# A change to a kernel

A Trainium2 kernel in raw Bass. Each change is traced through the code before it is run; then its result is given, and at the end why.

## The inputs

From the reference program:

~~~python
kernel_name = 'mk_flamingo_gated_d1_seqx_r4_5f5b74'
~~~

The reference program's inputs, by name, type and shape:

~~~text
x: float32 [4, 512, 512]
ctx_2048: float32 [4, 1024, 512]
g_xattn: float32 [1]
g_ffn: float32 [1]
L0_xattn_Wq: float32 [512, 512]
L0_xattn_bq: float32 [512]
L0_xattn_Wkv: float32 [512, 1024]
L0_xattn_bkv: float32 [1024]
L0_xattn_Wp: float32 [512, 512]
L0_xattn_bp: float32 [512]
L0_ffn_w1: float32 [2048, 512]
L0_ffn_b1: float32 [2048]
L0_ffn_ln_g: float32 [2048]
L0_ffn_ln_b: float32 [2048]
L0_ffn_w2: float32 [512, 2048]
L0_ffn_b2: float32 [512]
~~~

## The kernel

This version passes the check below. Parts that the changes do not touch are left out, as marked.

~~~python
from contextlib import ExitStack
import numpy as np
import concourse.bass as bass
from concourse import mybir
F32 = mybir.dt.float32
BF16 = mybir.dt.bfloat16
FP16 = mybir.dt.float16
U16 = mybir.dt.uint16
U8 = mybir.dt.uint8
ALU = mybir.AluOpType
ACT = mybir.ActivationFunctionType
AX_X = mybir.AxisListType.X
RADD = bass.bass_isa.ReduceOp.add
P = 128
C = 512
CT = C // P
H = 16
D = C // H
ROWS = 4 * 512
KEYS = 4 * 1024
QT = ROWS // P
KT = KEYS // P
INNER = 2048
IT = INNER // P
EPS = 1e-5
QK_SCALE = float(np.float32(1.0) / np.float32(np.sqrt(D)))
ROUND = 1.5 * 2.0 ** 23
# ... lines 28 to 35 stand in the diff
    return bass.ds(start, size)
def after(eng, sem, value):
    if not isinstance(value, int) or value > 0:
        eng.wait_ge(sem, value)
def pipelined(eng, total, unroll, lag, step):
    for g in range(total + lag):
        step(g, g % unroll)
def live(g, total):
    return not isinstance(g, int) or 0 <= g < total
def unit_head(g):
    return g >> 4
def heads(ap):
    return ap.rearrange("p (h d) -> p h d", d=D)
def part(parts, a):
    return parts[:, a * CT:(a + 1) * CT, :].rearrange("p k c -> p (k c)")
def per_head(ap):
    return ap.unsqueeze(2).to_broadcast([P, H, D])
class Core:
    def __init__(self, nc, stack, stage):
        self.nc, self.stack, self.stage = nc, stack, stage
    def sb(self, name, shape, dt):
        return self.stack.enter_context(self.nc.sbuf_tensor(f"{self.stage}_{name}", shape, dt))
    def ps(self, name, shape, dt):
        return self.stack.enter_context(self.nc.psum_tensor(f"{self.stage}_{name}", shape, dt))
    def sem(self, name):
        return self.stack.enter_context(self.nc.semaphore(f"{self.stage}_{name}"))
def keep_alloc(c):
    return {
        "ident32": c.sb("ident32", [P, P], F32),
        "identb": c.sb("identb", [P, P], BF16),
# ... lines 66 to 68 left out
        "nsq": c.sb("nsq", [P, UNITS], F32),
# ... lines 70 to 74 left out
def project_queries(nc, t, kept, next_loads):
    with ExitStack() as stack:
# ... lines 77 to 84 left out
        scaled = [c.sb(f"scaled{i}", [P, C], F32) for i in range(2)]
# ... lines 86 to 88 left out
        sq = c.sb("sq", [P, UNITS], F32)
# ... lines 90 to 99 left out
        ps_in = [c.ps(f"ps_in{i}", [P, CT, P], F32) for i in range(2)]
        ps_q = [c.ps(f"ps_q{i}", [P, C], F32) for i in range(2)]
        ps_t = [c.ps(f"ps_t{i}", [P, CT, P], BF16) for i in range(2)]
# ... lines 103 to 108 left out
        const = c.sem("const")
# ... lines 110 to 136 left out
        with nc.Block() as block:
            @block.sync
            def _(sp):
# ... lines 140 to 157 left out
                for buffer, source, sem in next_loads:
                    sp.dma_start(buffer, source).then_inc(sem, 16)
# ... lines 160 to 163 left out
            def _(pe):
                pe.wait_ge(const, 1)
                def step(g, s):
                    if live(g - 1, QT):
# ... lines 168 to 170 left out
                        for k in range(CT):
                            last = pe.transpose(ps_in[r][:, k, :], norm[r][:, k * P:(k + 1) * P], kept["ident32"][:, :])
                        last.then_inc(x_turned, 1)
                    if live(g - 2, QT):
# ... lines 175 to 178 left out
                        for k in range(CT):
                            last = pe.matmul(ps_q[s][:, :], inT[s][:, k, :], wq[:, k, :], start=(k == 0), stop=(k == CT - 1))
                        last.then_inc(q_ready, 1)
                    if live(g - 5, QT):
# ... lines 183 to 185 left out
                        for k in range(CT):
                            last = pe.transpose(ps_t[r][:, k, :], q_int[r][:, k * P:(k + 1) * P], kept["identb"][:, :])
                        last.then_inc(q_turned, 1)
                pipelined(pe, QT, 2, 7, step)
            @block.scalar
            def _(act):
                act.dma_start(wq[:, :, :], t["L0_xattn_Wq"].rearrange("(k p) n -> p k n", p=P)).then_inc(q_weights_in, 16)
                act.dma_start(bq[:, :], t["L0_xattn_bq"].partition_broadcast(P)).then_inc(q_weights_in, 16)
                act.wait_ge(const, 2)
                def step(g, s):
                    if live(g, QT):
                        after(act, var_ready, g + 1)
                        after(act, xn_ready, g - 1)
                        act.activation(sd[:, s:s + 1], mv[:, s, 1:2], ACT.Sqrt, bias=eps[:, 0:1]).then_inc(sd_ready, 1)
                    if live(g - 1, QT):
# ... lines 201 to 203 left out
                        act.copy(inT[r][:, :, :], ps_in[r][:, :, :]).then_inc(x_kept, 1)
                    if live(g - W_LAG, QT):
# ... lines 206 to 208 left out
                        for w in range(2):
                            act.activation(w_abs[w][:, :], w_in[w][n % 2][:, :], ACT.Abs,
                                           accum_out=sums[:, w, n:n + 1]).then_inc(w_summed, 1)
                    if live(g - 6, QT):
                        after(act, q_turned, g - 5)
                        act.copy(q_stage[:, :, ds((g - 6) * P, P)], ps_t[s][:, 0:CT, :]).then_inc(q_kept, 1)
                pipelined(act, QT, 2, 7, step)
            @block.gpsimd
            def _(pool):
# ... lines 218 to 222 left out
                pool.tensor_copy(kept["identb"][:, :], kept["ident32"][:, :])
# ... lines 224 to 229 left out
            def _(dve):
# ... lines 231 to 282 left out
                dve.tensor_scalar(kept["nsq"][:, :], sq[:, :], -1.0, None, ALU.mult)
# ... lines 284 to 289 left out
IN_BUFS = 4
# ... lines 291 to 296 left out
def project_keys_values(nc, t, kept, wkv, bkv, weights_in, ctx_in, ctx_loaded, w_in, w_loaded, k_first, q_first):
    with ExitStack() as stack:
        c = Core(nc, stack, "kv")
        BLOCKS = 3 * CT // 2
# ... lines 301 to 324 left out
        v_ready = c.sem("v_ready")
# ... lines 326 to 342 left out
        UNROLL = 8
        NPER = 9
        K_STORES, V_STORES = 4, 4
        with nc.Block() as block:
            @block.sync
            def _(sp):
                def step(g, s):
# ... lines 350 to 359 left out
                    if g == KT + 3:
                        for j in range(V_STORES):
                            store_values(KT // GRP - 1, j)
                    if s % 2 and live(g - 4, KT):
                        cols, slot = ds((g - 5) * P, 2 * P), (s - 4) % 4 // 2
                        after(sp, parts_kept, 2 * (g - 3))
                        for a in range(3):
                            sp.dma_start(k_first[a * D:(a + 1) * D, cols],
                                         k_stage[slot][0:D, a * CT, :]).then_inc(k_stored[slot], 16)
                        sp.dma_start(t["k_parts"][:, :, cols].rearrange("n p r -> p n r"),
                                     k_stage[slot][:, :, :]).then_inc(k_stored[slot], 16)
                def store_values(i, j):
                    part = slice(j * H // V_STORES, (j + 1) * H // V_STORES)
                    sp.wait_ge(v_biased, (i + 1) * GRP)
                    sp.dma_start(t["v_raws"][part, :, i * GRP * D:(i + 1) * GRP * D].rearrange("h p k -> p h k"),
                                 v_stage[i % 2][:, part, :, :].rearrange("p h k d -> p h (k d)")).then_inc(v_stored[i % 2], 16)
                for a in range(3):
                    sp.dma_start(q_first[a * D:(a + 1) * D, :], t["q_ints"][0, :, :]).then_inc(q_loaded, 16)
                for g in range(KT + 6):
                    step(g, g % UNROLL)
                for i in range(2):
                    sp.wait_ge(k_stored[i], 16 * K_STORES * KT // 4)
                    sp.wait_ge(v_stored[i], 16 * V_STORES * KT // GRP // 2)
                sp.wait_ge(q_loaded, 48)
            @block.tensor
            def _(pe):
                pe.wait_ge(weights_in, 32)
                def step(g, s):
                    if live(g, KT):
                        pe.wait_ge(ctx_loaded[g % IN_BUFS], 16 * (g // IN_BUFS + 1))
                        after(pe, ctx_kept, g - 1)
                        for k in range(CT):
                            last = pe.transpose(ps_in[s % 2][:, k, :], ctx_in[g % IN_BUFS][:, k * P:(k + 1) * P], kept["ident32"][:, :])
                        last.then_inc(ctx_turned, 1)
                    if live(g - 2, KT):
                        after(pe, tern_ready, g - 1)
                        after(pe, w_kept, g - 3)
                        for k in range(CT):
                            last = pe.transpose(ps_w[s % 2][:, k, :], tern[s % 2][:, k * P:(k + 1) * P], kept["identb"][:, :])
                        last.then_inc(w_turned, 1)
                    if live(g - 1, KT):
# ... lines 401 to 403 left out
                        for k in range(CT):
                            last = pe.matmul(ps_v[:, :], inT[r][:, k, :], wkv[:, k, C:2 * C], start=(k == 0), stop=(k == CT - 1))
                        last.then_inc(v_ready, 1)
                        after(pe, kv_math, NPER * (g - 2) + 3 if live(g - 2, KT) else 0)
                        for k in range(CT):
                            last = pe.matmul(ps_k[:, :], inT[r][:, k, :], wkv[:, k, 0:C], start=(k == 0), stop=(k == CT - 1))
                        last.then_inc(k_ready, 1)
                    if live(g - 3, KT):
                        r = (s - 3) % 2
                        after(pe, parts_ready, g - 2)
                        for half in range(2):
                            after(pe, parts_kept, 2 * (g - 4) + half + 1 if live(g - 4, KT) else 0)
                            for n in range(BLOCKS):
                                last = pe.transpose(ps_t[half][:, n, :], parts[r][:, half * BLOCKS + n, :], kept["identb"][:, :])
                            last.then_inc(parts_turned, 1)
                    if g == KT:
                        pe.wait_ge(v_mag, 1)
                        for k in range(CT):
                            last = pe.transpose(ps_v[:, k * P:(k + 1) * P], v_max[:, k * P:(k + 1) * P], kept["ident32"][:, :])
                        last.then_inc(mag_turned, 1)
                for g in range(KT + 5):
                    step(g, g % UNROLL)
                pe.wait_ge(v_math, 4)
                for row, bank in ((2, ps_v), (1, ps_k)):
                    for k in range(CT):
                        last = pe.transpose(bank[:, k * P:(k + 1) * P], v_col[:, row, k:k + 1].to_broadcast([P, P]), kept["ident32"][:, :])
                last.then_inc(scales_turned, 1)
            @block.scalar
            def _(act):
                def step(g, s):
                    if live(g, KT):
                        after(act, ctx_turned, g + 1)
                        after(act, k_ready, g - 1)
                        act.copy(inT[s % 2][:, :, :], ps_in[s % 2][:, :, :]).then_inc(ctx_kept, 1)
                    if live(g - 4, KT):
                        r = (s - 4) % 4
                        if r % 2 == 0 and live(g - 8, KT):
                            after(act, k_stored[r // 2], K_STORES * (4 * (g - r) - 16))
                        for half in range(2):
                            after(act, parts_turned, 2 * (g - 4) + half + 1)
                            act.copy(k_stage[r // 2][:, half * BLOCKS:(half + 1) * BLOCKS, (r % 2) * P:(r % 2 + 1) * P],
                                     ps_t[half][:, :, :]).then_inc(parts_kept, 1)
                    if live(g - 2, KT):
                        r = (s - 2) % UNROLL
                        after(act, w_turned, g - 1)
                        if r % 2:
                            act.copy(kept["w2T"][:, r // 2 * CT:(r // 2 + 1) * CT, ds((g - 2 - r) * (P // UNROLL), P)],
                                     ps_w[s % 2][:, :, :]).then_inc(w_kept, 1)
                        else:
                            act.copy(kept["w1T"][:, :, ds((g - 2) * (P // 2), P)], ps_w[s % 2][:, :, :]).then_inc(w_kept, 1)
                    if live(g - 2, KT):
                        r = (s - 2) % 2
                        after(act, kv_math, NPER * (g - 1))
                        after(act, parts_turned, 2 * (g - 3) if live(g - 3, KT) else 0)
                        act.copy(part(parts[r], 0), kq[r][:, :]).then_inc(hi_ready, 1)
                        after(act, rest_ready, g - 1)
                        act.copy(part(parts[r], 1), rest[r][:, :]).then_inc(mid_ready, 1)
                for g in range(KT + 5):
                    step(g, g % UNROLL)
            @block.gpsimd
            def _(pool):
                def step(g, s):
                    if live(g - 2, KT):
# ... lines 467 to 472 left out
                for g in range(KT + 5):
                    step(g, g % UNROLL)
            @block.vector
            def _(dve):
# ... lines 477 to 480 left out
                def step(g, s):
                    if live(g - 1, KT):
                        r = (s - 1) % 2
                        scale = kept["w_scale"][:, r:r + 1]
                        n = (g - 1) % IN_BUFS
                        dve.wait_ge(w_loaded[n], 16 * ((g - 1) // IN_BUFS + 1))
                        dve.tensor_scalar(w_in[n][:, :], w_in[n][:, :], scale, ROUND, ALU.mult, ALU.add).then_inc(w_math, 1)
# ... lines 488 to 490 left out
                        after(dve, v_ready, g)
# ... lines 492 to 494 left out
                        dve.tensor_tensor(v_tile, heads(ps_v[:, :]), heads(bkv[:, C:2 * C]), ALU.add).then_inc(v_biased, 1)
                        dve.wait_ge(w_math, 2 * g - 1)
                        dve.tensor_scalar(w_in[n][:, :], w_in[n][:, :], -ROUND, -1.0, ALU.add, ALU.max).then_inc(w_math, 1)
                        dve.wait_ge(v_biased, g)
                        dve.tensor_tensor(heads(v_max[:, :]), v_tile, heads(v_max[:, :]), ALU.max).then_inc(kv_math, 1)
                        dve.scalar_tensor_tensor(heads(v_low[:, :]), v_tile, -1.0, heads(v_low[:, :]), ALU.mult, ALU.max).then_inc(kv_math, 1)
# ... lines 501 to 503 left out
                        if isinstance(g, int) and g == KT:
# ... lines 505 to 507 left out
                        dve.tensor_tensor(raw[r][:, :], ps_k[:, :], bkv[:, 0:C], ALU.add).then_inc(kv_math, 1)
# ... lines 509 to 512 left out
                        dve.tensor_scalar(small[:, 1, :], small[:, 0, :], 1.0 / 127.0, 1e-8, ALU.mult, ALU.max).then_inc(kv_math, 1)
                        dve.wait_ge(kv_math, done + 5)
                        dve.reciprocal(small[:, 2, :], small[:, 1, :]).then_inc(kv_math, 1)
                        dve.wait_ge(kv_math, done + 6)
                        dve.tensor_tensor(heads(norm[r][:, :]), heads(raw[r][:, :]), per_head(small[:, 2, :]), ALU.mult).then_inc(kv_math, 1)
                        dve.wait_ge(kv_math, done + 7)
                        dve.tensor_scalar(norm[r][:, :], norm[r][:, :], ROUND, -ROUND, ALU.add, ALU.add).then_inc(kv_math, 1)
                        dve.wait_ge(kv_math, done + 8)
                        after(dve, parts_ready, g - 2)
                        dve.tensor_tensor(heads(kq[r][:, :]), heads(norm[r][:, :]), per_head(small[:, 1, :]), ALU.mult).then_inc(kv_math, 1)
                for g in range(KT + 5):
                    step(g, g % UNROLL)
                dve.wait_ge(mag_turned, 1)
                dve.tensor_reduce(v_col[:, 0, :], ps_v[:, :].rearrange("p (k q) -> p k q", q=P), AX_X, ALU.max).then_inc(v_math, 1)
                dve.wait_ge(v_math, 2)
                dve.tensor_scalar(v_col[:, 1, :], v_col[:, 0, :], 1.0 / 127.0, 1e-8, ALU.mult, ALU.max).then_inc(v_math, 1)
                dve.wait_ge(v_math, 3)
                dve.reciprocal(v_col[:, 2, :], v_col[:, 1, :]).then_inc(v_math, 1)
                dve.wait_ge(scales_turned, 1)
                dve.tensor_copy(kept["v_inv"][:, :], ps_v[:, :])
                dve.tensor_copy(kept["sv"][:, :], ps_k[:, :])
def attend(nc, t, kept, o_sum, den, k_first, q_first):
    with ExitStack() as stack:
# ... lines 536 to 558 stand in the diff
        scaled_ready = c.sem("scaled_ready")
        v_scaled = c.sem("v_scaled")
        v_upped = c.sem("v_upped")
# ... lines 562 to 569 stand in the diff
        LOAD_UNITS, PER_PART, FIRST_PIECE = 8, 4, 5
# ... lines 571 to 579 stand in the diff
                def load_piece(h, i):
                    slot = h % 2
                    k, first = h // (P // D), h % (P // D) * D
                    for n in range(3 * PER_PART * i // LOAD_UNITS, 3 * PER_PART * (i + 1) // LOAD_UNITS):
                        a, cols = n // PER_PART, slice(n % PER_PART * KEYS // PER_PART, (n % PER_PART + 1) * KEYS // PER_PART)
                        sp.dma_start(k_head[slot][a * D:(a + 1) * D, cols],
                                     t["k_parts"][a * CT + k, first:first + D, cols]).then_inc(kq_loaded[slot], 16)
                    if i in Q_WITH:
                        part = Q_WITH.index(i)
                        sp.dma_start(q_head[slot][part * D:(part + 1) * D, :], t["q_ints"][h, :, :]).then_inc(kq_loaded[slot], 16)
                    if i in V_WITH:
                        load_values(h, V_WITH.index(i))
                def load_values(h, half):
                    cols = slice(half * KT * D // 2, (half + 1) * KT * D // 2)
                    if half == 0:
                        after(sp, v_ready, h)
                    sp.dma_start(v_raw[:, cols], t["v_raws"][h, :, cols]).then_inc(v_loaded, 16)
# ... lines 597 to 606 stand in the diff
                            after(sp, pv_ready, (h - 1) * QT)
# ... lines 608 to 654 stand in the diff
                    u = g % S_BUFS
                    pool.wait_ge(scaled_ready, (g + 1) * NCH)
                    after(pool, row_ready, g)
# ... lines 658 to 686 stand in the diff
                    act.wait_ge(v_scaled, h + 1)
                    act.activation(v_raw[:, :], v_raw[:, :], ACT.Copy, bias=ROUND).then_inc(v_upped, 1)
# ... lines 689 to 696 stand in the diff
                    if live(g - O_LAG, UNITS):
# ... lines 698 to 712 stand in the diff
        GRP = 4
        wp = c.sb("wp", [P, CT, C], F32)
        bp = c.sb("bp", [P, C], F32)
        gate = c.sb("gate", [P, 1], F32)
        gate_tanh = c.sb("gate_tanh", [P, 1], F32)
        eps_sq = c.sb("eps_sq", [P, 1], F32)
        p_step = c.sb("p_step", [P, 2, UNITS], F32)
        x_in = [c.sb(f"x_in{i}", [P, C], F32) for i in range(GRP)]
        scaled = [c.sb(f"scaled{i}", [P, C], F32) for i in range(2)]
        out = [c.sb(f"out{i}", [P, C], F32) for i in range(2)]
        outT = [c.sb(f"outT{i}", [P, CT, P], F32) for i in range(2)]
        biased = [c.sb(f"biased{i}", [P, C], F32) for i in range(2)]
        centred = [c.sb(f"centred{i}", [P, C], F32) for i in range(GRP)]
        upped = [c.sb(f"upped{i}", [P, C], FP16) for i in range(GRP)]
        squares = [c.sb(f"squares{i}", [P, C], BF16) for i in range(2)]
        row_sum = c.sb("row_sum", [P, GRP], F32)
        mean = c.sb("mean", [P, GRP], F32)
        dev = c.sb("dev", [P, GRP], F32)
        row = c.sb("row", [P, 6, GRP], F32)
        sd = c.sb("sd", [P, GRP], F32)
        ps_in = [c.ps(f"ps_in{i}", [P, CT, P], F32) for i in range(2)]
        ps_p = [c.ps(f"ps_p{i}", [P, C], F32) for i in range(2)]
        ps_n = [c.ps(f"ps_n{i}", [P, CT, P], FP16) for i in range(2)]
        loaded = c.sem("loaded")
        x_loaded = [c.sem(f"x_loaded{i}") for i in range(GRP)]
        const = c.sem("const")
        gate_ready = c.sem("gate_ready")
        p_step_ready = c.sem("p_step_ready")
        scaled_ready = c.sem("scaled_ready")
# ... lines 742 to 757 left out
        N_LAG = GRP + 2
        x_tiles = t["x"].rearrange("b (i p) c -> p (b i) c", p=P)
        with nc.Block() as block:
            @block.sync
            def _(sp):
# ... lines 763 to 767 left out
                for buffer, source, sem in next_loads:
                    sp.dma_start(buffer, source).then_inc(sem, 16)
# ... lines 770 to 776 left out
            def _(pool):
                pool.wait_ge(p_step_ready, 2)
                steps = p_step[:, 1, :].rearrange("p (h i) -> p h i", i=QT)
                def step(g, s):
                    if live(g, QT):
                        after(pool, out_ready, g - 1)
                        pool.tensor_tensor(heads(scaled[s % 2][:, :]), heads(o_sum[:, ds(g * C, C)]),
                                           steps[:, :, ds(g, 1)].to_broadcast([P, H, D]), ALU.mult).then_inc(scaled_ready, 1)
                        pool.wait_ge(scaled_ready, g + 1)
                        after(pool, out_turned, g - 1)
                        pool.tensor_tensor(out[s % 2][:, :], scaled[s % 2][:, :], kept["sv"][:, :], ALU.mult).then_inc(out_ready, 1)
                pipelined(pool, QT, GRP, GRP, step)
            @block.tensor
            def _(pe):
                pe.wait_ge(loaded, 48)
                def step(g, s):
                    if live(g, QT):
                        after(pe, out_kept, g - 1)
                        pe.wait_ge(out_ready, g + 1)
                        for k in range(CT):
                            last = pe.transpose(ps_in[s % 2][:, k, :], out[s % 2][:, k * P:(k + 1) * P], kept["ident32"][:, :])
                        last.then_inc(out_turned, 1)
                    if live(g - 1, QT):
# ... lines 800 to 802 left out
                        for k in range(CT):
                            last = pe.matmul(ps_p[r][:, :], outT[r][:, k, :], wp[:, k, :], start=(k == 0), stop=(k == CT - 1))
                        last.then_inc(proj_ready, 1)
                    if live(g - N_LAG, QT):
                        after(pe, ints_kept, g - N_LAG - 1)
                        after(pe, upped_ready, g - N_LAG + 1)
                        for k in range(CT):
                            last = pe.transpose(ps_n[s % 2][:, k, :], upped[(s - N_LAG) % GRP][:, k * P:(k + 1) * P], kept["ident16"][:, :])
                        last.then_inc(ints_turned, 1)
                pipelined(pe, QT, GRP, N_LAG, step)
            @block.scalar
            def _(act):
                act.wait_ge(loaded, 48)
                act.activation(gate_tanh[:, :], gate[:, :], ACT.Tanh).then_inc(gate_ready, 1)
                act.wait_ge(const, 1)
                def step(g, s):
                    if live(g, QT):
                        after(act, proj_ready, g - 1)
                        after(act, out_turned, g + 1)
                        act.copy(outT[s % 2][:, :, :], ps_in[s % 2][:, :, :]).then_inc(out_kept, 1)
                    if live(g - N_LAG, QT):
                        after(act, ints_turned, g - N_LAG + 1)
                        act.activation(ints_T[:, :, ds((g - N_LAG) * P, P)], ps_n[s % 2][:, :, :], ACT.Copy,
                                       bias=-UP16S).then_inc(ints_kept, 1)
                    if live(g - 1, QT):
# ... lines 828 to 830 left out
                        act.activation(squares[i % 2][:, :], centred[i][:, :], ACT.Square, accum_out=dev[:, i:i + 1]).then_inc(dev_ready, 1)
                    if s == 0 and live(g - 1, QT):
                        act.wait_ge(dev_ready, g)
                        act.activation(sd[:, :], dev[:, :], ACT.Sqrt, bias=eps_sq[:, 0:1], scale=(1.0 + EPS) / C).then_inc(sd_ready, 1)
                pipelined(act, QT, GRP, N_LAG, step)
            @block.vector
            def _(dve):
                dve.memset(eps_sq[:, :], EPS * EPS).then_inc(const, 1)
                dve.reciprocal(p_step[:, 0, :], den[:, :]).then_inc(p_step_ready, 1)
# ... lines 840 to 842 left out
                def step(g, s):
                    if live(g, QT):
# ... lines 845 to 847 left out
                        dve.tensor_tensor(biased[s % 2][:, :], ps_p[s % 2][:, :], bp[:, :], ALU.add).then_inc(biased_ready, 1)
                        dve.wait_ge(x_loaded[s], 4 * (g - s) + 16)
                        dve.wait_ge(biased_ready, g + 1)
                        dve.scalar_tensor_tensor(x1, biased[s % 2][:, :], gate_tanh[:, 0:1], x_in[s][:, :],
                                                 ALU.mult, ALU.add, accum_out=row_sum[:, s:s + 1]).then_inc(x_ready, 1)
                        dve.wait_ge(x_ready, g + 1)
                        after(dve, centred_ready, g - GRP + 1)
                        dve.tensor_scalar(mean[:, s:s + 1], row_sum[:, s:s + 1], 1.0 / C, None, ALU.mult).then_inc(mean_ready, 1)
# ... lines 856 to 861 left out
                    if s == GRP - 1 and live(g, QT):
# ... lines 863 to 868 left out
                        dve.tensor_tensor(row[:, 2, :], row[:, 1, :], row[:, 0, :], ALU.mult).then_inc(row_math, 1)
                        dve.wait_ge(row_math, done + 2)
                        dve.tensor_scalar(row[:, 3, :], row[:, 2, :], 1e-5, 1.0 / 127.0, ALU.max, ALU.mult).then_inc(row_math, 1)
                        dve.wait_ge(row_math, done + 3)
                        dve.tensor_scalar(step_1[:, ds(g - s, GRP)], row[:, 3, :], kept["w_step"][:, 0:1], None, ALU.mult)
                        dve.reciprocal(row[:, 4, :], row[:, 3, :]).then_inc(row_math, 1)
                        dve.wait_ge(row_math, done + 4)
                        dve.tensor_tensor(row[:, 5, :], row[:, 1, :], row[:, 4, :], ALU.mult).then_inc(row_math, 1)
                        dve.wait_ge(row_math, done + 5)
                        for i in range(GRP):
                            after(dve, ints_turned, g - 2 * GRP + 2 + i)
                            dve.tensor_scalar(upped[i][:, :], centred[i][:, :], row[:, 5, i:i + 1], UP16S,
                                              ALU.mult, ALU.add).then_inc(upped_ready, 1)
                pipelined(dve, QT, GRP, GRP, step)
def feed_forward(nc, t, kept, x1, ints_T, step_1, rows, loaded):
    with ExitStack() as stack:
# ... lines 885 to 911 left out
        ps_o = [c.ps(f"ps_o{i}", [P, C], F32) for i in range(2)]
        const = c.sem("const")
# ... lines 914 to 939 left out
        with nc.Block() as block:
            @block.sync
            def _(sp):
# ... lines 943 to 949 left out
            def _(pe):
                def round_(G, _):
                    def first_product(i):
                        if live(G, NG):
                            tile = G * GRP + i
                            ints = pe.snap(tile * P) if not isinstance(tile, int) else tile * P
                            for j in range(NB):
                                after(pe, pre_ready, (tile - 1) * NB + (j + 1))
                                for k in range(CT):
                                    last = pe.matmul(ps_h[j][:, :], ints_T[:, k, ds(ints, P)], kept["w1T"][:, k, j * C:(j + 1) * C],
                                                     start=(k == 0), stop=(k == CT - 1))
                                last.then_inc(h_ready, 1)
                    def turn(i):
                        if live(G - 2, NG):
                            tile = (G - 2) * GRP + i
                            pe.wait_ge(upped_ready, tile + 1)
                            for half in range(2):
                                after(pe, ints_kept, 2 * tile - 1 + half)
                                for k in range(IT // 2):
                                    at = (half * (IT // 2) + k) * P
                                    last = pe.transpose(ps_t[half][:, k, :], upped[i % 2][:, at:at + P], kept["ident16"][:, :])
                                last.then_inc(ints_turned, 1)
                    def second_product(i):
                        if live(G - 2, NG):
# ... lines 974 to 976 left out
                            for k in range(IT):
                                last = pe.matmul(ps_o[i % 2][:, :], intsT2[i][:, k, :], kept["w2T"][:, k, :],
# ... lines 979 to 1001 left out
            def _(act):
# ... lines 1003 to 1005 left out
                def round_(G, _):
# ... lines 1007 to 1012 left out
                    if live(G - 1, NG):
                        for i in range(GRP):
                            act.wait_ge(shift_ready, G)
                            after(act, upped_ready, (G - 2) * GRP + (i + 1))
                            act.activation(act_out[i][:, :], pre[i][:, :], ACT.Identity, bias=shift[:, i:i + 1],
                                           scale=rstd[:, i:i + 1]).then_inc(norm_ready, 1)
                    if live(G, NG):
# ... lines 1020 to 1026 left out
                        for i in range(GRP):
                            after(act, dev_ready, first + i)
                            act.wait_ge(mean_ready, first + i + 1)
                            act.activation(squares[:, :], pre[i][:, :], ACT.Square, bias=mean_neg[:, i:i + 1],
                                           accum_out=dev[:, i:i + 1]).then_inc(dev_ready, 1)
# ... lines 1032 to 1040 left out
            def _(pool):
# ... lines 1042 to 1058 left out
            def _(dve):
# ... lines 1060 to 1062 left out
                def round_(G, _):
# ... lines 1064 to 1096 left out
                    def first_product(i):
                        if live(G, NG):
                            tile = G * GRP + i
                            at = dve.snap(tile) if not isinstance(tile, int) else tile
# ... lines 1101 to 1139 left out
def gated_layer(nc, x, ctx_2048, g_xattn, g_ffn, L0_xattn_Wq, L0_xattn_bq, L0_xattn_Wkv, L0_xattn_bkv, L0_xattn_Wp, L0_xattn_bp,
# ... lines 1141 to 1151 left out
    with ExitStack() as stack:
        c = Core(nc, stack, "layer")
        kept = keep_alloc(c)
        o_sum = c.sb("o_sum", [P, ROWS // P * C], F32)
        den = c.sb("den", [P, UNITS], F32)
        head_stack = stack.enter_context(ExitStack())
        first = Core(nc, head_stack, "first")
        k_first = first.sb("k_head", [3 * D, KEYS], BF16)
        q_first = first.sb("q_head", [3 * D, ROWS], BF16)
# ... lines 1161 to 1208 left out
~~~

## The check

Each version is built for the chip and then run in the instruction-level simulator with its race detector on. The run must end, and the outputs must be finite and agree with the reference within bounds. A version can fail by a data race, a semaphore race, a deadlock, NaN or inf, wrong values, a read of memory that it has not written, or a refusal by the build. The simulator fills memory that was never written with NaN and refuses most reads of bytes that still belong to an earlier tile.

## Change 1, to the kernel above

~~~diff
--- before.py
+++ after.py
@@ -28,8 +28,8 @@
 UP16S = 1536.0
 LOG255 = float(np.log(255.0))
 UNITS = H * QT
-WIDTHS = (1536, 1536, 1024)
-STARTS = (0, 1536, 3072)
+WIDTHS = (1024, 1024, 1024, 1024)
+STARTS = (0, 1024, 2048, 3072)
 WIDEST = max(WIDTHS)
 NCH = len(WIDTHS)
 def ds(start, size):
@@ -536,23 +536,32 @@
         c = Core(nc, stack, "att")
         S_BUFS = 3
         R_BUFS = 2
-        T_BUFS = 2
-        C_BUFS = 4
-        PIECES = 2
-        HALF = KT // 2
+        P_BUFS = 2
+        C_BUFS = 3
+        PIECES = 4
+        PIECE = KT // PIECES
+        BY_VECTOR = (0,2)
+        BY_SCALAR = tuple(i for i in range(PIECES) if i not in BY_VECTOR)
+        BANKS = 3
         k_head = [k_first, c.sb("k_head", [3 * D, KEYS], BF16)]
         q_head = [q_first, c.sb("q_head", [3 * D, ROWS], BF16)]
         v_head = [c.sb(f"v_head{i}", [P, KT * D], BF16) for i in range(2)]
         scaled = [c.sb(f"scaled{i}", [P, KEYS], F32) for i in range(S_BUFS)]
-        pairs = [c.sb(f"pairs{i}", [P, KEYS // 2], U16) for i in range(R_BUFS)]
-        pairsT = [c.sb(f"pairsT{i}", [P, HALF, P], U16) for i in range(T_BUFS)]
+        levels = [c.sb(f"levels{i}", [P, KEYS], U8) for i in range(R_BUFS)]
+        probs = [c.sb(f"probs{i}", [P, KEYS], BF16) for i in range(P_BUFS)]
+        ones = c.sb("ones", [P, P], BF16)
+        less = c.sb("less", [1, P], F32)
+        v_sum = [c.sb(f"v_sum{i}", [P, D], F32) for i in range(2)]
         probsT = [c.sb(f"probsT{i}", [P, KT, P], BF16) for i in range(C_BUFS)]
         low = [c.sb(f"low{i}", [P, NCH], F32) for i in range(S_BUFS)]
         v_raw = c.sb("v_raw", [P, KT * D], F32)
         low_row = c.sb("low_row", [P, 1], F32)
         bias_row = c.sb("bias_row", [P, S_BUFS], F32)
         scores = [c.ps(f"scores{i}", [P, WIDEST], F32) for i in range(2)]
-        ps_o = [c.ps(f"ps_o{i}", [P, C], F32) for i in range(2)]
+        turned = [c.ps(f"turned{i}", [P, PIECE, P], BF16) for i in range(BANKS)]
+        ps_all = c.ps("ps_all", [P, C], F32)
+        ps_o = [ps_all[:, i * 2 * D:i * 2 * D + D] for i in range(2)]
+        ps_sum = ps_all[:, 4 * D:5 * D]
         kq_loaded = [c.sem(f"kq_loaded{i}") for i in range(2)]
         v_loaded = c.sem("v_loaded")
         scores_ready = c.sem("scores_ready")
@@ -562,8 +571,13 @@
         v_ready = c.sem("v_ready")
         low_ready = c.sem("low_ready")
         row_ready = c.sem("row_ready")
-        pairs_ready = c.sem("pairs_ready")
-        pairs_turned = [c.sem(f"pairs_turned{i}") for i in range(T_BUFS)]
+        levels_ready = c.sem("levels_ready")
+        turned_ready = c.sem("turned_ready")
+        kept_by_vector = c.sem("kept_by_vector")
+        kept_by_scalar = c.sem("kept_by_scalar")
+        const = c.sem("const")
+        v_sum_ready = c.sem("v_sum_ready")
+        v_sum_kept = c.sem("v_sum_kept")
         probs_ready = c.sem("probs_ready")
         pv_ready = c.sem("pv_ready")
         o_kept = c.sem("o_kept")
@@ -571,9 +585,14 @@
         Q_WITH, V_WITH = (0, 2, 4), (1, 3)
         V_UNIT, V_FIRST = 12, 2
         KQ_LOADS, V_LOADS = 16 * (3 * PER_PART + len(Q_WITH)), 16 * len(V_WITH)
-        C_LAG = 2
-        V_LAG, O_LAG = 5, 5
+        C_LAG = 1
+        T_LAG, V_LAG, O_LAG = 3, 4, 5
         UNROLL = 2 * QT
+        def words(ap):
+            return ap.rearrange("p k q -> p (k q)").bitcast(F32)
+        def keep_piece(copy, u, i, kept_sem):
+            copy(words(probsT[u % C_BUFS][:, i * PIECE:(i + 1) * PIECE, :]),
+                 words(turned[(u * PIECES + i) % BANKS][:, :, :])).then_inc(kept_sem, 1)
         with nc.Block() as block:
             @block.sync
             def _(sp):
@@ -597,10 +616,7 @@
                 for half in range(2):
                     load_values(0, half)
                 for g in range(UNITS):
-                    b = g % T_BUFS
-                    after(sp, probs_ready, (g - T_BUFS + 1) * PIECES)
-                    sp.wait_ge(pairs_ready, g + 1)
-                    sp.dma_start_transpose(pairsT[b][:, :, :], pairs[g % R_BUFS][:, :]).then_inc(pairs_turned[b], 16)
+                    sp.wait_ge(levels_ready, g + 1)
                     h, i = g // QT + 1, g % QT - FIRST_PIECE
                     if 0 <= i < LOAD_UNITS and h < H:
                         if i == 0:
@@ -608,47 +624,74 @@
                         load_piece(h, i)
             @block.tensor
             def _(pe):
-                def keep_clock(bank, slot, at, times):
-                    for _ in range(times):
-                        pe.matmul(bank[:, :], q_head[slot][:, at:at + P], k_head[slot][:, 0:C], start=True, stop=True)
+                def turn(u, i):
+                    n = u * PIECES + i
+                    if i == 0:
+                        pe.wait_ge(probs_ready, u + 1)
+                    if n >= BANKS:
+                        v, j = divmod(n - BANKS, PIECES)
+                        if j in BY_VECTOR:
+                            pe.wait_ge(kept_by_vector, v * len(BY_VECTOR) + BY_VECTOR.index(j) + 1)
+                        else:
+                            pe.wait_ge(kept_by_scalar, v * len(BY_SCALAR) + BY_SCALAR.index(j) + 1)
+                    for k in range(PIECE):
+                        at = (i * PIECE + k) * P
+                        last = pe.transpose(turned[n % BANKS][:, k, :], probs[u % P_BUFS][:, at:at + P], kept["identb"][:, :])
+                    last.then_inc(turned_ready, 1)
+                def sum_values(h):
+                    pe.wait_ge(v_ready, h + 1)
+                    after(pe, v_sum_kept, h)
+                    for k in range(KT):
+                        last = pe.matmul(ps_sum, ones[:, :], v_head[h % 2][:, k * D:(k + 1) * D], start=(k == 0), stop=(k == KT - 1))
+                    last.then_inc(v_sum_ready, 1)
+                def weigh(r):
+                    h = r // QT
+                    if r % QT == 0:
+                        pe.wait_ge(v_sum_kept, h + 1)
+                    after(pe, kept_by_vector, (r + 1) * len(BY_VECTOR))
+                    pe.wait_ge(kept_by_scalar, (r + 1) * len(BY_SCALAR))
+                    after(pe, o_kept, r - 1)
+                    for k in range(KT):
+                        pe.matmul(ps_o[r % 2], probsT[r % C_BUFS][:, k, :], v_head[h % 2][:, k * D:(k + 1) * D],
+                                  start=(k == 0), stop=False)
+                    pe.matmul(ps_o[r % 2], less[0:1, :], v_sum[h % 2][0:1, :], start=False, stop=True).then_inc(pv_ready, 1)
                 def step(g, s):
                     slot, at = s // QT, (s % QT) * P
-                    r = (s - V_LAG) % UNROLL
                     if live(g, UNITS) and s % QT == 0:
                         after(pe, kq_loaded[slot], ((g >> 5) + slot) * KQ_LOADS)
                     for j in range(NCH):
                         if live(g, UNITS):
-                            buffer = scores[(s * NCH + j) % 2]
+                            buffer = scores[j % 2]
                             after(pe, scaled_ready, g * NCH + (j - 1))
                             for x in range(0, WIDTHS[j], 512):
                                 last = pe.matmul(buffer[:, x:x + 512], q_head[slot][:, at:at + P],
                                                  k_head[slot][:, STARTS[j] + x:STARTS[j] + x + 512], start=True, stop=True)
                             last.then_inc(scores_ready, 1)
-                        if j == 0 and live(g - V_LAG, UNITS):
-                            after(pe, o_kept, g - V_LAG - 1)
-                            keep_clock(ps_o[r % 2], slot, at, 3)
-                        if j == 1 and live(g - V_LAG, UNITS):
-                            if r % QT == 0:
-                                pe.wait_ge(v_ready, unit_head(g - V_LAG) + 1)
-                            pe.wait_ge(probs_ready, (g - V_LAG) * PIECES + PIECES)
-                            for k in range(KT):
-                                last = pe.matmul(ps_o[r % 2][:, 0:D], probsT[r % C_BUFS][:, k, :],
-                                                 v_head[r // QT][:, k * D:(k + 1) * D], start=(k == 0), stop=(k == KT - 1))
-                            last.then_inc(pv_ready, 1)
                         if j == 2 and live(g - V_LAG, UNITS):
-                            after(pe, o_kept, g - V_LAG)
-                            keep_clock(ps_o[(r + 1) % 2], slot, at, 3)
+                            weigh(g - V_LAG)
+                        if live(g - T_LAG, UNITS):
+                            turn(g - T_LAG, j)
+                    if g % QT == T_LAG and g < UNITS:
+                        sum_values(g // QT)
+                pe.wait_ge(const, 2)
                 pipelined(pe, UNITS, UNROLL, V_LAG, step)
             @block.vector
             def _(dve):
-                for g in range(UNITS):
+                for g in range(UNITS + T_LAG):
                     u = g % S_BUFS
-                    after(dve, pairs_ready, g - S_BUFS + 1)
+                    if live(g, UNITS):
+                        after(dve, levels_ready, g - S_BUFS + 1)
                     for j in range(NCH):
-                        dve.wait_ge(scores_ready, g * NCH + (j + 1))
-                        dve.tensor_scalar(scaled[u][:, STARTS[j]:STARTS[j] + WIDTHS[j]], scores[(g * NCH + j) % 2][:, 0:WIDTHS[j]],
-                                          kept["nsq"][:, g:g + 1], None, ALU.mult, ALU.min,
-                                          accum_out=low[u][:, j:j + 1]).then_inc(scaled_ready, 1)
+                        if live(g, UNITS):
+                            dve.wait_ge(scores_ready, g * NCH + (j + 1))
+                            dve.tensor_scalar(scaled[u][:, STARTS[j]:STARTS[j] + WIDTHS[j]], scores[j % 2][:, 0:WIDTHS[j]],
+                                              kept["nsq"][:, g:g + 1], None, ALU.mult, ALU.min,
+                                              accum_out=low[u][:, j:j + 1]).then_inc(scaled_ready, 1)
+                        v = g - T_LAG
+                        if live(v, UNITS) and j in BY_VECTOR:
+                            dve.wait_ge(turned_ready, v * PIECES + j + 1)
+                            after(dve, pv_ready, v - C_BUFS + 1)
+                            keep_piece(dve.tensor_copy, v, j, kept_by_vector)
             @block.gpsimd
             def _(pool):
                 def lowest(g):
@@ -658,29 +701,28 @@
                     pool.tensor_scalar(low_row[:, :], low[u][:, 0:1], low[u][:, 1:2], low[u][:, 2:3],
                                        ALU.min, ALU.min).then_inc(low_ready, 1)
                     pool.wait_ge(low_ready, g + 1)
-                    pool.tensor_scalar(bias_row[:, u:u + 1], low_row[:, :], 1.0, LOG255, ALU.mult, ALU.add).then_inc(row_ready, 1)
-                def unpack(g):
-                    b = g % T_BUFS
-                    pool.wait_ge(pairs_turned[b], (g // T_BUFS + 1) * 16)
-                    after(pool, pv_ready, g - C_BUFS + 1)
-                    turned = pairsT[b][:, :, :].rearrange("p k q -> p (k q)").bitcast(U8)
-                    for parity in range(PIECES):
-                        pool.tensor_copy(probsT[g % C_BUFS][:, parity * HALF:(parity + 1) * HALF, :].rearrange("p k q -> p (k q)"),
-                                         turned.rearrange("p (n two) -> p two n", two=2)[:, parity, :]).then_inc(probs_ready, 1)
+                    pool.tensor_scalar(bias_row[:, u:u + 1], low_row[:, :], low[u][:, 3:4], LOG255, ALU.min, ALU.add).then_inc(row_ready, 1)
+                def raise_levels(g):
+                    pool.wait_ge(levels_ready, g + 1)
+                    after(pool, turned_ready, (g - P_BUFS + 1) * PIECES)
+                    pool.tensor_scalar(probs[g % P_BUFS][:, :], levels[g % R_BUFS][:, :], 1.0, 0.0,
+                                       ALU.add, ALU.add).then_inc(probs_ready, 1)
                 def scale_values(h):
                     pool.wait_ge(v_loaded, (h + 1) * V_LOADS)
                     raw = v_raw[:, :].rearrange("p (k d) -> p k d", d=D)
                     pool.tensor_tensor(raw, raw, kept["v_inv"][:, h * D:(h + 1) * D].unsqueeze(1).to_broadcast([P, KT, D]),
                                        ALU.mult).then_inc(v_scaled, 1)
+                pool.memset(ones[:, :], 1.0).then_inc(const, 1)
+                pool.memset(less[:, :], -1.0).then_inc(const, 1)
                 for g in range(UNITS + C_LAG):
                     if live(g, UNITS):
                         lowest(g)
-                    if g == V_FIRST:
+                    if g == V_FIRST - 1:
                         scale_values(0)
                     if g % QT == V_UNIT and g // QT + 1 < H:
                         scale_values(g // QT + 1)
                     if live(g - C_LAG, UNITS):
-                        unpack(g - C_LAG)
+                        raise_levels(g - C_LAG)
             @block.scalar
             def _(act):
                 def quantise_values(h):
@@ -689,8 +731,12 @@
                     act.wait_ge(v_upped, h + 1)
                     after(act, pv_ready, (h - 1) * QT)
                     act.activation(v_head[h % 2][:, :], v_raw[:, :], ACT.Copy, bias=-ROUND).then_inc(v_ready, 1)
+                def keep_sum(h):
+                    act.wait_ge(v_sum_ready, h + 1)
+                    after(act, pv_ready, (h - 1) * QT)
+                    act.copy(v_sum[h % 2][:, :], ps_sum).then_inc(v_sum_kept, 1)
                 for g in range(UNITS + O_LAG):
-                    if g == V_FIRST + 1:
+                    if g == V_FIRST:
                         quantise_values(0)
                     if g % QT == V_UNIT + 1 and g // QT + 1 < H:
                         quantise_values(g // QT + 1)
@@ -698,15 +744,22 @@
                         r = g - O_LAG
                         act.wait_ge(pv_ready, r + 1)
                         act.copy(o_sum[:, (r % QT) * C + (r // QT) * D:(r % QT) * C + (r // QT + 1) * D],
-                                 ps_o[r % 2][:, 0:D]).then_inc(o_kept, 1)
+                                 ps_o[r % 2]).then_inc(o_kept, 1)
+                    v = g - T_LAG
+                    if live(v, UNITS):
+                        for i in BY_SCALAR:
+                            act.wait_ge(turned_ready, v * PIECES + i + 1)
+                            after(act, pv_ready, v - C_BUFS + 1)
+                            keep_piece(act.copy, v, i, kept_by_scalar)
+                    if g % QT == T_LAG and g < UNITS:
+                        keep_sum(g // QT)
                     if live(g, UNITS):
                         u = g % S_BUFS
                         act.wait_ge(row_ready, g + 1)
                         if live(g - R_BUFS, UNITS):
-                            act.wait_ge(pairs_turned[g % T_BUFS], (g // T_BUFS) * 16)
-                        act.activation(pairs[g % R_BUFS][:, :].bitcast(U8).rearrange("p (c two) -> p two c", two=2),
-                                       scaled[u][:, :].rearrange("p (two c) -> p two c", two=2), ACT.Exp,
-                                       bias=bias_row[:, u:u + 1], scale=-1.0, accum_out=den[:, g:g + 1]).then_inc(pairs_ready, 1)
+                            act.wait_ge(probs_ready, g - R_BUFS + 1)
+                        act.activation(levels[g % R_BUFS][:, :], scaled[u][:, :], ACT.Exp,
+                                       bias=bias_row[:, u:u + 1], scale=-1.0, accum_out=den[:, g:g + 1]).then_inc(levels_ready, 1)
 def mix(nc, t, kept, o_sum, den, ints_T, step_1, next_loads):
     with ExitStack() as stack:
         c = Core(nc, stack, "mix")
~~~

### Trace

1. Hunks in order.
   - WIDTHS/STARTS become four chunks of 1024, so NCH is 4.
   - The attend buffers drop pairs/pairsT and gain levels, probs, ones, less and v_sum. probsT goes from 4 to 3 buffers.
   - In PSUM, three `turned` tiles arrive, and `ps_all` is sliced into two ps_o views and ps_sum.
   - Semaphores levels_ready, turned_ready, kept_by_vector, kept_by_scalar, const, v_sum_ready and v_sum_kept are added. The lags change.
   - SP loses the transposing DMA.
   - PE gains turn, sum_values and weigh, and loses keep_clock.
   - DVE and ACT each copy two pieces per unit. Pool's unpack becomes raise_levels.
   - ACT gains keep_sum, and its exp writes levels.

2. Sizes. ROWS=2048 gives QT=16 and UNITS=256; KT=32, D=32, PIECE=8. In PSUM, scores take 2 x 4 KiB (4 banks), turned 3 x 8·128·2 = 2 KiB (3 banks) and ps_all 1 bank: 8 of 8. In SBUF, probs adds 16 KiB while pairsT (8 KiB) and one probsT (8 KiB) go. ones, less and v_sum add about 1 KiB. The growth is small and the live tiles add to roughly 200 KiB, short of the 208 KiB limit.

3. Do key order and values survive? Before, byte parity two and column c meant key two·2048+c, so block parity·16+k held keys (parity·16+k)·128+p. Now block i·8+k is columns at = (i·8+k)·128, the same key order against v_head block k. `raise_levels` writes level+1, range 1..256, exact in bf16. Each F32 word made of two such values is a normal number, so a float copy keeps its bits. The added 1 contributes sum(v), and `less[0:1, :]` (-1) times `v_sum[h % 2][0:1, :]` removes it inside the same group. The ones matmul puts column sums on every partition, so partition 0 holds the sum. Values agree.

4. Row minimum: `low[u][:, 0:1]`, `1:2`, `2:3`, then `3:4` with LOG255 by min and add. Four chunks, four columns, all read. Two pointer scalars in the first instruction are both F32. Pool touches SBUF only. Closed by that line.

5. Scores buffers: `scores[j % 2]` with `after(pe, scaled_ready, g * NCH + (j - 1))`. For g=1, j=0 the wait is 3, meaning chunk 2 of unit 0, the last user of buffer 0. For g=0, j=2 it is 1. Correct.

6. Turned slots. turn(0,3) has n=3, so v=0, j=0, and it waits kept_by_vector >= 1. turn(1,0): n=4, v=0, j=1, kept_by_scalar >= 1. turn(1,1): j=2, kept_by_vector >= 2. turn(1,2): n=6, j=3, kept_by_scalar >= 2. Each is the previous user of that bank. Readers wait turned_ready v·4+j+1. Each turned tile fills its own bank, so PE and the reader of another slot do not meet.

7. levels: exp(g) waits probs_ready >= g-1, so raise(g-2) is done. probs: raise(g) waits turned_ready >= (g-1)·4, so unit g-2 is fully turned. probsT: copy v waits pv_ready >= v-2, so weigh(v-3) is done, matching three slots. scaled: DVE waits levels_ready >= g-2. All four distances equal the buffer counts.

8. Deadlock at g=3: PE issues scores(3,0), which needs scaled_ready 11, then turn(0,0), which needs probs_ready 1, raised in Pool's trip 1. DVE then copies piece 0. turn(0,3) needs only that copy. ACT takes pieces 1 and 3, then keep_sum(0). PE's sum_values(0) needs v_ready 1 from ACT trip 2, whose input comes from Pool trip 1. weigh(0) in PE step 4 needs v_sum_kept 1. At a general g, ACT's first wait is pv_ready for g-5, issued in PE step g-1; no cycle forms. The tail ends at PE step 259 with weigh(255) and ACT trip 260 with its copy. Pool's tail raises 255. No wait lacks its increment.

9. Head change: load_piece(h) waits pv_ready (h-1)·16, so head h-2's slots are free. quantise_values(h) and keep_sum(h) use the same count for v_head and v_sum. For h=2, keep_sum waits pv_ready 16, and head 0's weigh calls are 0..15. Sound.

10. Accumulation groups in ps_all: `start=(k == 0)` clears written bits over the bank. PE runs each weigh and each sum_values to its end before another starts, so no open group is cut. The Trainium skill's PSUM page says only bits are cleared, not bytes, so an earlier result remains readable.

11. Can PE write the ps_all bank while ACT reads it? The views are `ps_all[:, i * 2 * D:i * 2 * D + D]`: columns 0..31 and 64..95, with ps_sum at 128..159, all in one 2 KiB bank and all on 128 partitions. weigh(r) waits `after(pe, o_kept, r - 1)`, so only copies through r-2 are complete. Take r=10: the wait is 9, so copy 8 is done. Copy 9, `act.copy(o_sum..., ps_o[1])`, happens in ACT trip 14 after pv_ready 10. weigh(10) is in PE step 14 and writes ps_o[0].

12. Does some other wait put copy 9 before weigh(10)? weigh(10) needs kept_by_scalar 22, from ACT trip 13, before copy 9 in ACT order. It needs kept_by_vector 22, from DVE trip 13. In step 14, turn(11,0) needs probs_ready 12, from levels 11 in ACT trip 11, and kept_by_scalar 21. turn(11,1) needs kept_by_vector 22. Scores(14,2) need scaled_ready 57, hence DVE trip 14, hence levels_ready 12. No wait reaches ACT trip 14, so copy 9 and weigh(10) are unordered.

13. Is disjointness by column enough? The Trainium skill's PSUM page says a TensorE write and a ScalarE read in one bank × quadrant collide even at disjoint columns. Before the change the two ps_o were whole [P, C] banks, so the two-deep wait was safe. Timing does not save it: copy 9 follows exp(13), a pass of 4096 elements, while PE's step 14 paces on DVE chunks, and weigh is 33 matmuls. Among 256 units an overlap is likely. sum_values(1) at step 19 likewise waits only v_ready and v_sum_kept, so it can overlap copy 14 or an earlier pending one.

14. Remaining: `pe.wait_ge(const, 2)` covers ones and less, both written by Pool. The fp32 K=1 matmul has both operands on partition 0. DVE never touches ps_all. Nothing else is open.

15. Weighing: values, counts and slots hold, and no deadlock appears. The one defect is PE writing and ACT reading the shared ps_all bank with a wait two units back. The bytes are disjoint, so a byte-level check alone would miss it; a bank-level one reports it. The forecast is a PSUM bank conflict, first between weigh(r+1) and the copy of unit r.

Verdict before the run: it fails with a data race (chance of passing: 36 in 100).

### Result

The version failed with a data race.

~~~text
PsumBankConflict: PSUM bank conflict (core 0): Activation READ(att_ps_all) and the earlier PE WRITE(att_ps_all) both use PSUM bank 7, partitions 0-31, and nothing orders them: the earlier instruction is PE instruction #1296 and engine Activation is only synchronized with PE instructions through #1269.
Prior Instruction I-4903 :  PE Matmult out=[dt.float32@att_ps_all_set+64:[[512, 128], [1, 32]]] in=[dt.bfloat16@att_v_head0_set+128:[[1024, 128], [1, 32]], dt.bfloat16@att_probsT1_set+512:[[4096, 128], [1, 128]]] start_tensor_calc=False stop_tensor_calc=False tile_size=(128, 128) tile_position=(0, 0) 
Current Instruction I-32942 : ACT TensorCopy wait:S[att_pv_ready]>=1 out=[dt.float32@layer_o_sum_set:[[8192, 128], [1, 32]]] in=[dt.float32@att_ps_all_set:[[512, 128], [1, 32]]]  update:S[att_o_kept]++1
~~~

## Trying a fix

Steps 11 to 13 found this: the copy of unit 0 waits only att_pv_ready>=1, while PE #1296, the k=4 matmul of weigh(1), writes att_ps_all+64 in bank 7. Both weigh and sum_values need every earlier output copy finished; keep_sum must therefore follow the previous head's last copy.

~~~diff
--- before.py
+++ after.py
@@ -642,4 +642,5 @@
                     pe.wait_ge(v_ready, h + 1)
                     after(pe, v_sum_kept, h)
+                    after(pe, o_kept, h * QT)
                     for k in range(KT):
                         last = pe.matmul(ps_sum, ones[:, :], v_head[h % 2][:, k * D:(k + 1) * D], start=(k == 0), stop=(k == KT - 1))
@@ -651,5 +652,5 @@
                     after(pe, kept_by_vector, (r + 1) * len(BY_VECTOR))
                     pe.wait_ge(kept_by_scalar, (r + 1) * len(BY_SCALAR))
-                    after(pe, o_kept, r - 1)
+                    after(pe, o_kept, r)
                     for k in range(KT):
                         pe.matmul(ps_o[r % 2], probsT[r % C_BUFS][:, k, :], v_head[h % 2][:, k * D:(k + 1) * D],
@@ -746,4 +747,6 @@
                         act.copy(o_sum[:, (r % QT) * C + (r // QT) * D:(r % QT) * C + (r // QT + 1) * D],
                                  ps_o[r % 2]).then_inc(o_kept, 1)
+                    if g % QT == V_LAG and g < UNITS:
+                        keep_sum(g // QT)
                     v = g - T_LAG
                     if live(v, UNITS):
@@ -752,6 +755,4 @@
                             after(act, pv_ready, v - C_BUFS + 1)
                             keep_piece(act.copy, v, i, kept_by_scalar)
-                    if g % QT == T_LAG and g < UNITS:
-                        keep_sum(g // QT)
                     if live(g, UNITS):
                         u = g % S_BUFS
~~~

Each PE write to ps_all now follows all earlier ACT reads of it. The risk is deadlock: sum_values(h) waits for copy 16h-1 in ACT trip 16h+4, so keep_sum(h) stands after that copy and before the piece copies, whose piece 3 lies behind weigh(16h). Every wait then points backwards. Buffers and semaphore totals stay the same. A numeric fault that the early stop hid remains possible. Chance of passing: 86 in 100.

The patched version passed the check.

The run confirms that the patched version ends in the simulator without race or deadlock and agrees with the reference; it was not run on a chip. It gives up `weigh(r)` overlapping copy r-1, needed in one bank. "every earlier output copy finished" is false for `sum_values(h)`: ACT order already put copy 16h-1 after `keep_sum(h)`, so `h * QT - 1` sufficed without the move. "Every wait then points backwards" is false: PE step 16h+3 awaits ACT trip 16h+4, without a cycle.

## Why change 1 failed

The deciding rule is in the Trainium skill's PSUM page: two engines in one bank × quadrant collide even at disjoint columns. Before the change each `ps_o` was a whole bank, so the two-unit wait was enough.

On a chip an overlap in time raises PSUM_COLLISION and can corrupt the read; how often is not run.

The trace in hindsight. Steps 11 and 12 decided it: the two-unit wait, then the search for any other ordering; both recount correctly.

Step 13 is false in "copy 14 or an earlier pending one": `weigh(15)` precedes `sum_values(1)` in PE step 19 and waits o_kept 14, so copies 0..13 are done, and copy 15 follows `keep_sum(1)` in ACT order. Copy 14 alone can overlap. That second fault is real in the printed code, though no run stopped at it; the patched version removes it.

The failing run stopped at unit 0. The patched version's pass bears out the values, and shows no deadlock in the version as patched.

To carry over. When PSUM tiles are merged into one bank, recheck per bank × quadrant that every two accesses by different engines, reads and writes alike, are ordered: a two-deep buffer wait protects separate banks, not column slices of one.
